# A change to a kernel

A Trainium2 kernel in raw Bass. Each change is traced through the code before it is run; then its result is given, and at the end why.

## The inputs

From the reference program:

~~~python
kernel_name = 'mk_xattn_ffn_d1_seqx_r2_6a9774'
~~~

The reference program's inputs, by name, type and shape:

~~~text
x: float32 [8, 512, 2048]
ctx_4096: float32 [8, 512, 2048]
L0_ffn_gate: float32 [8, 16]
L0_ffn_kernel: float32 [2048, 2048]
L0_ffn_bias: float32 [2048]
L0_ffn_lora_A: float32 [16, 32, 2048]
L0_ffn_lora_B: float32 [16, 2048, 32]
L0_ffn_lora_A_shared: float32 [32, 2048]
L0_ffn_lora_B_shared: float32 [2048, 32]
~~~

## The kernel

This version passes the check below. Parts that the changes do not touch are left out, as marked.

~~~python
from contextlib import ExitStack
import concourse.bass as bass
import numpy as np
from concourse import mybir
FP32 = mybir.dt.float32
FP16 = mybir.dt.float16
U32 = mybir.dt.uint32
ALU = mybir.AluOpType
ACT = mybir.ActivationFunctionType
AXX = mybir.AxisListType.X
P = 128
B, L, D = 8, 512, 2048
TT = L // P
GC = 512
GPB = D // GC
NG = B * GPB
CT = GC // P
HALF = L // 2
TOPK = int(2 * np.log(L))
NT = B * TT
KT = D // P
NL, RANK = 16, 32
NLT = NL * RANK // P
EPS = 1e-5
NEG = float(np.float32(-3.0e38))
# ... lines 26 to 31 stand in the diff
def dft_tables():
    n = np.arange(HALF)[:, None].astype(np.float64)
    f = np.arange(P)[None, :].astype(np.float64)
# ... lines 35 to 48 left out
        return np.ascontiguousarray(a.reshape(2, P, 4, P).transpose(1, 0, 2, 3), dtype=dt)
    high = fwd_w.astype(np.float16).astype(np.float64)
    pair = np.stack([lay(high, np.float16), lay(fwd_w - high, np.float16)], axis=1)
    return lay(fwd, np.float32), pair, np.ascontiguousarray(inv, dtype=np.float32)
def ahead(b, g, k):
    c = (g + k) // GPB
    return (b + c if c else b), (g + k) % GPB
def later(b, i):
    return not (isinstance(b, int) and b == 0 and i == 0)
def build(nc, x, ctx, gateT, w, bias, lora_a, lora_bT, lora_as, lora_bsT, fwd_tab, inv_tab, eye, rank_sel, nyq_mask, fwd_pair, out):
# ... lines 59 to 65 stand in the diff
    w_t = w.rearrange("(k p) o -> k p o", p=P)
    w_b = w.rearrange("(b k p) o -> b k p o", p=P, b=B)
    w_pair_b = w_pair.rearrange("a (b k) p o -> a b k p o", b=B)
    with ExitStack() as outer:
        def sb(name, shape, dt=FP32, where=outer):
            return where.enter_context(nc.sbuf_tensor(name, shape, dt))
        def sem(name, where=outer):
            return where.enter_context(nc.semaphore(name))
        ident = sb("ident", [P, P])
        rsb = sb("rsb", [P, TT])
        nbb = sb("nbb", [P, TT])
        rsn = sb("rsn", [P, TT])
        nbn = sb("nbn", [P, TT])
# ... lines 79 to 85 stand in the diff
            ws = sb("ws", [P, 4, D], FP32, st)
            bn = sb("bn", [P, 2 * TT, TT * 6], FP32, st)
            mv = sb("mv", [P, 2 * TT, 2], FP32, st)
            var_eps = sb("var_eps", [P, 2 * TT], FP32, st)
            negmean = sb("negmean", [P, 2 * TT], FP32, st)
            la = sb("la", [P, NLT, D], FP32, st)
            lb = sb("lb", [P, NLT, D], FP32, st)
            las = sb("las", [RANK, D], FP32, st)
# ... lines 94 to 111 stand in the diff
            s_ws_used = sem("s_ws_used", st)
            s_gcol = sem("s_gcol", st)
# ... lines 114 to 118 left out
            s_at_out = sem("s_at_out", st)
            s_bt = sem("s_bt", st)
# ... lines 121 to 136 stand in the diff
                            sp.dma_start(xs[:, k, :], x_g[b, :, k, :]).then_inc(s_xs[k], 16)
                    for k in range(KT):
                        if k >= 4:
                            sp.wait_ge(s_ws_used, k - 3)
# ... lines 141 to 151 stand in the diff
                        src = gateT.rearrange("(k n) b -> n k b", n=P // RANK)[n].partition_broadcast(RANK)
                        pool.dma_start(gcol[n * RANK:(n + 1) * RANK, :, :], src).then_inc(s_gcol, 16)
# ... lines 154 to 156 left out
                    for b, (rs, nb) in enumerate(((rsb, nbb), (rsn, nbn))):
                        cols = slice(b * TT, (b + 1) * TT)
# ... lines 159 to 184 stand in the diff
                        if i >= 4:
                            pe.wait_ge(s_at_out, i - 3)
                        for k in range(NLT):
                            nc.tensor.matmul(ps[:, i % 4, 0:B * RANK], la[:, k, i * P:(i + 1) * P],
# ... lines 189 to 194 stand in the diff
                        for k in range(NLT):
                            last = nc.tensor.matmul(ps[:, 4 + i % 4, :],
                                                    gsel[:, k, 4 * (i // 4):4 * (i // 4) + 4, :].rearrange("p b r -> p (b r)"),
                                                    lb[:, k, (i % 4) * 512:(i % 4 + 1) * 512],
                                                    start=(k == 0), stop=(k == NLT - 1))
                        last.then_inc(s_bt, 1)
                @block.vector
                def _(dve):
                    chain = [0]
                    def link(ins):
                        chain[0] += 1
                        ins.then_inc(s_mine, 1)
                        dve.wait_ge(s_mine, chain[0])
# ... lines 208 to 210 left out
                    dve.wait_ge(s_gcol, 16 * (P // RANK))
                    nc.vector.tensor_tensor(gsel[:, :, :, :].rearrange("p k b r -> p (k b) r"),
                                            gcol[:, :, :].rearrange("p k b -> p (k b)").unsqueeze(2).broadcast_to([P, NLT * B, RANK]),
                                            rsel[:, :].unsqueeze(1).broadcast_to([P, NLT * B, RANK]), ALU.mult).then_inc(s_gsel, 1)
                    for t in range(2 * TT):
                        dve.wait_ge(s_xs[t % TT], 16 * (t // TT + 1))
                        for c in range(TT):
                            last = nc.vector.bn_stats(bn[:, t, 6 * c:6 * c + 6], xs[:, t % TT, c * 512:(c + 1) * 512])
                        last.then_inc(s_xs_used, 1)
                    dve.wait_ge(s_xs_used, 2 * TT)
                    for t in range(2 * TT):
                        last = nc.vector.bn_aggr(mv[:, t, :], bn[:, t, :])
                    last.then_inc(s_mv, 1)
# ... lines 224 to 251 stand in the diff
            it = sb("it", [P, 4, HALF], FP32, st)
            nyq = sb("nyq", [P, 1], FP32, st)
# ... lines 254 to 307 left out
            own = sem("own", st)
# ... lines 309 to 327 left out
            with nc.Block() as block:
                @block.sync
                def _(sp):
                    def load(b, g):
                        cols = slice(g * GC, (g + 1) * GC)
# ... lines 333 to 342 left out
                    def step(b, g, more, lead, rows):
                        n = GPB * b + g
                        if more:
                            sp.wait_ge(z_spec, 4 * n + 8)
                            load(*ahead(b, g, 3))
                        sp.wait_ge(wch_ok, n + 1)
                        sp.wait_ge(wcl_ok, n + 1)
                        half_cols = slice((g % 2) * (D // 2), (g % 2 + 1) * (D // 2))
                        sp.dma_start(w_pair_b[0, b, g // 2, :, half_cols], wch[:, :]).then_inc(s_wst, 16)
                        sp.dma_start(w_pair_b[1, b, g // 2, :, half_cols], wcl).then_inc(s_wst, 16)
                        if lead:
                            sp.wait_ge(s_wst, 32 * n + 32)
                            load_weights(*ahead(b, g, 1))
                        if rows:
                            sp.wait_ge(row_used, n + 1)
                            nb, nt = ahead(b, g, 1)
                            sp.dma_start(xrow[:, :], x_g[nb + 2, :, nt, :]).then_inc(s_xrow, 16)
                        sp.wait_ge(out_add, 4 * n + 4)
                        sp.dma_start(x2_g[b, :, :, g * GC:(g + 1) * GC], xv[:, :, :]).then_inc(s_st, 16)
                        if lead:
                            sp.wait_ge(s_st, 16 * n + 16)
                            load_residual(*ahead(b, g, 1))
# ... lines 365 to 389 left out
                def _(pool):
                    def prepare(b, g):
                        m, k = GPB * b + g, g % 2
                        seen = 16 * (2 * b + g // 2 + 1)
                        pool.wait_ge(s_c[k], seen)
                        pool.wait_ge(s_v, 16 * m + 16)
                        row = vrow[:, :].unsqueeze(1).broadcast_to([P, 2, GC])
                        if later(b, g):
                            pool.wait_ge(v_spec, 4 * m)
                        nc.gpsimd.tensor_tensor(va[:, :, :], cg[:, k, 0:2, :], cg[:, k, 2:4, :], ALU.add).then_inc(v_fold, 1)
                        nc.gpsimd.tensor_tensor(cg[:, k, 0:2, :], cg[:, k, 0:2, :], cg[:, k, 2:4, :], ALU.subtract).then_inc(v_fold, 1)
                        nc.gpsimd.tensor_tensor(zs[:, k, :, :], cg[:, k, 2:4, :], row, ALU.add).then_inc(v_fold, 1)
                        nc.gpsimd.tensor_tensor(cg[:, k, 2:4, :], cg[:, k, 2:4, :], row, ALU.subtract).then_inc(v_fold, 1)
                        if later(b, g):
                            pool.wait_ge(q_spec, 4 * m)
                        pool.wait_ge(q_norm, 4 * m + 4)
                        nc.gpsimd.tensor_tensor(qa[:, :, :], xg[:, k, 0:2, :], xg[:, k, 2:4, :], ALU.add).then_inc(q_fold, 1)
                        nc.gpsimd.tensor_tensor(xg[:, k, 0:2, :], xg[:, k, 0:2, :], xg[:, k, 2:4, :], ALU.subtract).then_inc(q_fold, 1)
# ... lines 408 to 438 left out
                    def step(b, g, more, lead, rows):
                        if more:
                            prepare(*ahead(b, g, 2))
                        if lead:
                            corr_sums(*ahead(b, g, 1))
                        out_sums(b, g)
                        if rows and g == GPB - 1:
                            next_rows(b)
# ... lines 447 to 459 left out
                def _(act):
                    def normalise(b, g):
                        k = g % 2
                        if g == 0 and later(b, g):
                            if not isinstance(b, int) or b > 1:
                                act.wait_ge(rsn_ok, 2 * b - 2)
                            nc.scalar.activation(rsb[:, :], rsn[:, :], ACT.Copy).then_inc(cols_ok, 1)
                            nc.scalar.activation(nbb[:, :], nbn[:, :], ACT.Copy).then_inc(cols_ok, 1)
                            act.wait_ge(cols_ok, 2 * b)
                        act.wait_ge(s_x[k], 16 * (2 * b + g // 2 + 1))
                        for t in range(TT):
                            nc.scalar.activation(xg[:, k, t, :], xg[:, k, t, :], ACT.Identity,
                                                 bias=nbb[:, t:t + 1], scale=rsb[:, t:t + 1]).then_inc(q_norm, 1)
# ... lines 473 to 516 left out
                    def step(b, g, more, lead, far):
                        n = GPB * b + g
                        transposed_out(b, g)
                        if lead:
                            store_spectrum(*ahead(b, g, 1), 1)
                        weights_high(b, g)
                        if lead:
                            corr_to_sbuf(*ahead(b, g, 1))
                        if more:
                            act.wait_ge(oprod, 9 * n + 9)
                            store_spectrum(*ahead(b, g, 2), 0)
                        if lead:
                            exponentials(*ahead(b, g, 1))
                        if far:
                            normalise(*ahead(b, g, 3))
                        if lead:
                            divide_w(*ahead(b, g, 1))
# ... lines 534 to 551 left out
                def _(pe):
                    def forward(bank, kind, src):
                        for k in range(2):
                            last = nc.tensor.matmul(ps[:, bank, :], ft[:, k, kind, :], src[k], start=(k == 0), stop=(k == 1))
                        return last
                    def forward_w(bank, kind, part):
                        for k in range(2):
                            for i, (tab, val) in enumerate(((0, 0), (1, 0), (0, 1))):
                                last = nc.tensor.matmul(ps[:, bank, :], fp[:, tab, k, kind, :], wt[:, val, 2 * part + k, :],
# ... lines 561 to 585 left out
                    def transpose_w(b, g):
                        n = GPB * b + g
                        pe.wait_ge(w_ready, 4 * n + 4)
                        for k in range(4):
                            if later(b, g):
                                pe.wait_ge(out_add, 4 * n - 3 + k)
                            for j in range(CT):
                                last = nc.tensor.transpose(ps[:, 4 + TURN[k], j * P:(j + 1) * P], wd[:, j, k * P:(k + 1) * P], ident[:, :])
# ... lines 594 to 605 left out
                    def correlation(b, g):
                        m = GPB * b + g
                        pe.wait_ge(cp_sum, 2 * m + 2)
                        for j in range(CT):
                            if later(b, g):
                                pe.wait_ge(oprod, 9 * m - (6 if j < 2 else 4))
                            for h in range(2):
                                for i in range(2):
                                    s = 2 * h + i
                                    last = nc.tensor.matmul(ps[:, TURN[j], h * HALF:(h + 1) * HALF], cp[:, s, j * P:(j + 1) * P],
                                                            it[:, s, :], start=(i == 0), stop=(i == 1))
                            last.then_inc(corr_spec, 1)
                    def output(b, g):
# ... lines 619 to 621 left out
                        for t in TURN:
                            if t == 0:
                                pe.wait_ge(op_sum, 6 * n + 6)
                            for s in range(4):
                                last = nc.tensor.matmul(ps[:, 4 + t, :], it[:, s, (t % 2) * P:(t % 2 + 1) * P], op[:, t // 2, s, :],
                                                        start=(s == 0), stop=(s == 3))
                            last.then_inc(out_spec, 1)
                    def step(b, g, more, lead):
                        if lead:
                            q_spectrum(*ahead(b, g, 1))
                        transpose_w(b, g)
                        if lead:
                            z_spectrum(*ahead(b, g, 1))
                        weight_spectra(b, g, lead)
                        if lead:
                            correlation(*ahead(b, g, 1))
                        if more:
                            v_spectrum(*ahead(b, g, 2))
                        output(b, g)
# ... lines 641 to 654 left out
                def _(dve):
# ... lines 656 to 695 left out
                    def out_products(b, g, lead):
                        n, k = GPB * b + g, g % 2
                        dve.wait_ge(z_out, 4 * n + 4)
                        for h in range(2):
# ... lines 700 to 721 left out
                            nc.vector.tensor_tensor(mhi[:, :, :], wl, z_i, ALU.mult).then_inc(oprod, 1)
                        nc.vector.tensor_tensor(op[0:1, 1, ER, :], op[0:1, 1, ER, :], vlast[:, :], ALU.add).then_inc(hi_sum, 1)
                        dve.wait_ge(oprod, 9 * n + 8)
                        nc.vector.tensor_tensor(op[:, 1, OR, :], mhr[:, 0, :], mhr[:, 1, :], ALU.add).then_inc(hi_sum, 1)
                        dve.wait_ge(oprod, 9 * n + 9)
                        nc.vector.tensor_tensor(op[:, 1, OI, :], mhi[:, 0, :], mhi[:, 1, :], ALU.subtract).then_inc(hi_sum, 1)
                    def top_lags(b, g):
                        m = GPB * b + g
                        dve.sem_clear(own)
                        if later(b, g):
                            dve.wait_ge(exp_ok, 4 * m)
                        for j in range(CT):
                            dve.wait_ge(corr_out, 4 * m + j + 1)
                            nc.vector.tensor_tensor(cr[:, j, 0:HALF], eo[:, j, 0:HALF], eo[:, j, HALF:L], ALU.add)
                            nc.vector.tensor_tensor(cr[:, j, HALF:L], eo[:, j, 0:HALF], eo[:, j, HALF:L], ALU.subtract).then_inc(own, 1)
                        for j in range(CT):
                            dve.wait_ge(own, j + 1)
                            nc.vector.max(m16[:, j, 0:8], cr[:, j, :]).then_inc(own, 1)
                        dve.wait_ge(own, 2 * CT)
                        nc.vector.tensor_scalar(nmax[:, :], m16[:, :, 0], -1.0, None, ALU.mult).then_inc(nmax_ok, 1)
                        for j in range(CT):
                            nc.vector.match_replace(eo[:, j, :], m16[:, j, 0:8], cr[:, j, :], NEG).then_inc(own, 1)
                        for j in range(CT):
                            dve.wait_ge(own, 2 * CT + j + 1)
                            nc.vector.max(m16[:, j, 8:16], eo[:, j, :]).then_inc(own, 1)
                        dve.wait_ge(own, 4 * CT)
                        nc.vector.memset(m16[:, :, TOPK:16], NEG).then_inc(own, 1)
                        dve.wait_ge(own, 4 * CT + 1)
                        for j in range(CT):
                            nc.vector.match_replace(eo[:, j, :], m16[:, j, 8:16], eo[:, j, :], NEG).then_inc(own, 1)
                        dve.wait_ge(exp_ok, 4 * m + 4)
                        for j in range(CT):
                            dve.wait_ge(own, 4 * CT + j + 2)
                            nc.vector.scalar_tensor_tensor(out=wd[:, j, :], in0=eo[:, j, :], scalar=NEG, in1=wd[:, j, :],
                                                           op0=ALU.is_le, op1=ALU.mult, accum_out=zsum[:, j:j + 1]).then_inc(own, 1)
                        dve.wait_ge(own, 6 * CT + 1)
                        if later(b, g):
                            dve.wait_ge(w_ready, 4 * m)
                        nc.vector.reciprocal(rz[:, :], zsum[:, :]).then_inc(rz_ok, 1)
                    def add_output(b, g):
                        n = GPB * b + g
                        for i, t in enumerate(TURN):
                            dve.wait_ge(out_spec, 4 * n + i + 1)
                            nc.vector.scalar_tensor_tensor(out=xv[:, t, :], in0=ps[:, 4 + t, :], scalar=1.0 / (WSCALE * TSCALE),
                                                           in1=xv[:, t, :], op0=ALU.mult, op1=ALU.add).then_inc(out_add, 1)
                    def step(b, g, lead, rows):
                        if lead:
                            corr_products_even(*ahead(b, g, 1))
                        w_rest(b, g)
                        if lead:
                            corr_products_odd(*ahead(b, g, 1))
                        if rows:
                            row_statistics(b, g)
                        weights_rest(b, g)
                        out_products(b, g, lead)
                        if lead:
                            top_lags(*ahead(b, g, 1))
                        add_output(b, g)
# ... lines 780 to 782 left out
                    for g in range(GPB):
                        step(0, g, True, True)
                    with dve.Fori(1, B - 2) as b:
                        for g in range(GPB):
                            step(b, g, True, True)
                    for g in range(GPB):
                        step(B - 2, g, True, False)
                    for g in range(GPB):
                        step(B - 1, g, g + 1 < GPB, False)
# ... lines 792 to 804 stand in the diff
            ve2 = sb("ve2", [P, 1], FP32, st)
# ... lines 806 to 815 stand in the diff
            own2 = sem("own2", st)
            ve_ok = sem("ve_ok", st)
# ... lines 818 to 822 left out
            hi_ok = sem("hi_ok", st)
            lo_ok = sem("lo_ok", st)
# ... lines 825 to 831 stand in the diff
                out_t = out.rearrange("b (t p) c -> b p t c", p=P)
                @block.sync
# ... lines 834 to 848 stand in the diff
                        sp.dma_start(w_lo[:, :, cols], w_pair[1, :, :, cols].rearrange("k p o -> p k o")).then_inc(s_w[c], 16)
                    def step(b, t, more):
                        n = TT * b + t
# ... lines 852 to 859 stand in the diff
                        step(0, t, True)
                    with sp.Fori(1, B - 1) as b:
                        for t in range(TT):
                            step(b, t, True)
                    for t in range(TT):
                        step(B - 1, t, t + 2 < TT)
# ... lines 866 to 868 left out
                def _(pool):
                    def prepare(b, t):
                        n = TT * b + t
# ... lines 872 to 913 stand in the diff
                                last = nc.tensor.transpose(ps[:, 4 + q, c * P:(c + 1) * P], h[:, i * P:(i + 1) * P], ident[:, :])
                            last.then_inc(ht_spec, 1)
                    def adapter_in(b, t):
# ... lines 917 to 931 stand in the diff
                        if later(b, t):
                            pe.wait_ge(y_ok, 4 * n)
                        else:
                            pe.wait_ge(s_w[c], 32)
                        cols = slice(c * 512, (c + 1) * 512)
# ... lines 937 to 952 stand in the diff
                        chunk(b, t, 2)
                        chunk(b, t, 3)
# ... lines 955 to 961 stand in the diff
                    with pe.Fori(1, B - 1) as b:
                        for t in range(TT):
                            step(b, t, True)
                    for t in range(TT):
                        step(B - 1, t, t + 1 < TT)
                @block.vector
                def _(dve):
                    def statistics(b, t):
# ... lines 970 to 972 left out
                        for c in range(4):
                            last = nc.vector.bn_stats(bn2[:, c, :], xt[:, k, c * 512:(c + 1) * 512])
                        last.then_inc(own2, 1)
# ... lines 976 to 978 left out
                        nc.vector.tensor_scalar(ve2[:, :], mv2[:, 1:2], EPS, None, ALU.add).then_inc(ve_ok, 1)
                        dve.wait_ge(rp_ok, n + 1)
                        if later(b, t):
                            dve.wait_ge(h_ok, n)
                        nc.vector.tensor_scalar(rs2[:, :], rp2[:, :], HSCALE, None, ALU.mult).then_inc(own2, 1)
                        dve.wait_ge(own2, 3)
                        nc.vector.tensor_scalar(nb2[:, :], mv2[:, 0:1], rs2[:, 0:1], -1.0, ALU.mult, ALU.mult).then_inc(nb_ok, 1)
                    def rest_of_h(b, t):
                        n, k = TT * b + t, t % 2
                        for q in range(4):
                            dve.wait_ge(hi_ok, 4 * n + q + 1)
                            nc.vector.tensor_tensor(h_lo[:, k, 4 * q:4 * q + 4, :], ps[:, 4 + q, :].rearrange("p (c t) -> p c t", t=P),
                                                    h_hi[:, k, 4 * q:4 * q + 4, :], ALU.subtract).then_inc(lo_ok, 1)
                    def adapter(b, t):
                        n = TT * b + t
# ... lines 994 to 1013 stand in the diff
                        finish(b, t, 2)
                        finish(b, t, 3)
# ... lines 1016 to 1021 stand in the diff
                        step(0, t, True)
                    with dve.Fori(1, B - 1) as b:
                        for t in range(TT):
                            step(b, t, True)
                    for t in range(TT):
                        step(B - 1, t, t + 1 < TT)
def kernel(x, ctx_4096, L0_ffn_gate, L0_ffn_kernel, L0_ffn_bias, L0_ffn_lora_A, L0_ffn_lora_B,
# ... lines 1029 to 1034 left out
    arrays = {
# ... lines 1036 to 1039 left out
        "bias": np.ascontiguousarray(L0_ffn_bias),
        "lora_a": np.ascontiguousarray(np.asarray(L0_ffn_lora_A).reshape(NL * RANK, D)),
# ... lines 1042 to 1057 left out
~~~

## The check

Each version is built for the chip and then run in the instruction-level simulator with its race detector on. The run must end, and the outputs must be finite and agree with the reference within bounds. A version can fail by a data race, a semaphore race, a deadlock, NaN or inf, wrong values, a read of memory that it has not written, or a refusal by the build. The simulator fills memory that was never written with NaN and refuses most reads of bytes that still belong to an earlier tile.

## Change 1, to the kernel above

~~~diff
--- before.py
+++ after.py
@@ -26,6 +26,7 @@
 WSCALE = 2.0 ** 14
 TSCALE = 2.0 ** 10
 HSCALE = 1024.0
+AXSCALE = 2.0 ** -21
 ER, EI, OR, OI = range(4)
 TURN = (2, 3, 0, 1)
 assert TT == 4 and GPB == 4 and CT == 4 and 8 < TOPK <= 16
@@ -59,7 +60,7 @@
     x2 = nc.dram_tensor("x2_scratch", [B, L, D + 1024], FP32).ap()[:, :, 0:D]
     beff = nc.dram_tensor("beff_scratch", [B * RANK, D], FP32).ap()
     w_pair = nc.dram_tensor("w_pair_scratch", [2, KT, P, D + 1024], FP16).ap()[:, :, :, 0:D]
-    a_pair = nc.dram_tensor("a_pair_scratch", [2, P, KT * (B + 1) * RANK], FP16).ap()
+    aeff = nc.dram_tensor("aeff_scratch", [B + 1, P, KT * RANK], FP32).ap()
     x_g = x.rearrange("b (t p) c -> b p t c", p=P)
     ctx_g = ctx.rearrange("b (t p) c -> b p t c", p=P)
     x2_g = x2.rearrange("b (t p) c -> b p t c", p=P)
@@ -79,7 +80,9 @@
         half = sb("half", [P, TT])
         w_scale = sb("w_scale", [P, 1])
         w_back = sb("w_back", [P, 1])
-        ax_fix = sb("ax_fix", [P, 1])
+        a_scale = sb("a_scale", [P, 1])
+        b_scale = sb("b_scale", [P, 1])
+        d_back = sb("d_back", [P, 1])
         ps = outer.enter_context(nc.psum_tensor("ps", [P, 8, 512], FP32))
         with ExitStack() as st:
             xs = sb("xs", [P, TT, D], FP32, st)
@@ -94,18 +97,17 @@
             rsel = sb("rsel", [P, RANK], FP32, st)
             gcol = sb("gcol", [P, NLT, B], FP32, st)
             gsel = sb("gsel", [P, NLT, B, RANK], FP32, st)
-            a_t = sb("a_t", [P, KT, B + 1, RANK], FP32, st)
+            bsh = sb("bsh", [RANK, D], FP32, st)
+            a_t = sb("a_t", [P, B + 1, KT, RANK], FP32, st)
             b_t = sb("b_t", [P, 2, D], FP32, st)
-            a_hi = sb("a_hi1", [P, KT, B + 1, RANK], FP16, st)
-            a_lo = sb("a_lo1", [P, KT, B + 1, RANK], FP16, st)
             wmax = sb("wmax", [P, KT], FP32, st)
-            top = sb("top", [P, 2], FP32, st)
-            topall = sb("topall", [P, 2], FP32, st)
-            pow2 = sb("pow2", [P, 2], FP32, st)
-            rpow = sb("rpow", [P, 2], FP32, st)
-            scl = sb("scl", [P, 2], FP32, st)
+            top = sb("top", [P, 4], FP32, st)
+            topall = sb("topall", [P, 4], FP32, st)
+            pow2 = sb("pow2", [P, 4], FP32, st)
+            rpow = sb("rpow", [P, 3], FP32, st)
             s_tab = sem("s_tab", st)
             s_lora = sem("s_lora", st)
+            s_bsh = sem("s_bsh", st)
             s_xs = [sem(f"s_xs{k}", st) for k in range(TT)]
             s_xs_used = sem("s_xs_used", st)
             s_ws = [sem(f"s_ws{k}", st) for k in range(4)]
@@ -121,16 +123,18 @@
             s_bt_out = sem("s_bt_out", st)
             s_top = sem("s_top", st)
             s_topall = sem("s_topall", st)
-            s_scale = sem("s_scale", st)
-            s_ahi = sem("s_ahi", st)
-            s_alo = sem("s_alo", st)
             s_store = sem("s_store", st)
             with nc.Block() as block:
                 @block.sync
                 def _(sp):
                     sp.dma_start(ident[:, :], eye).then_inc(s_tab, 16)
                     sp.dma_start(rsel[:, :], rank_sel).then_inc(s_tab, 16)
+                    sp.dma_start(las[:, :], lora_as).then_inc(s_lora, 16)
+                    sp.dma_start(la[:, :, :], lora_a.rearrange("(k p) i -> p k i", p=P)).then_inc(s_lora, 16)
                     for b in range(2):
+                        if b:
+                            sp.dma_start(lb[:, :, :], lora_bT.rearrange("(k p) o -> p k o", p=P)).then_inc(s_lora, 16)
+                            sp.dma_start(bsh[:, :], lora_bsT).then_inc(s_bsh, 16)
                         for k in range(TT):
                             if b:
                                 sp.wait_ge(s_xs_used, k + 1)
@@ -141,11 +145,9 @@
                         sp.dma_start(ws[:, k % 4, :], w_t[k]).then_inc(s_ws[k % 4], 16)
                     sp.wait_ge(s_bt_out, 8)
                     sp.dma_start(beff.rearrange("(m p) o -> p m o", p=P), b_t[:, :, :]).then_inc(s_store, 16)
-                    sp.wait_ge(s_ahi, 1)
-                    sp.dma_start(a_pair[0], a_hi[:, :, :, :].rearrange("p k b r -> p (k b r)")).then_inc(s_store, 16)
-                    sp.wait_ge(s_alo, 1)
-                    sp.dma_start(a_pair[1], a_lo[:, :, :, :].rearrange("p k b r -> p (k b r)")).then_inc(s_store, 16)
-                    sp.wait_ge(s_store, 48)
+                    sp.wait_ge(s_at_out, KT)
+                    sp.dma_start(aeff.rearrange("b p f -> p b f"), a_t[:, :, :, :].rearrange("p b k r -> p b (k r)")).then_inc(s_store, 16)
+                    sp.wait_ge(s_store, 32)
                 @block.gpsimd
                 def _(pool):
                     for n in range(P // RANK):
@@ -159,26 +161,21 @@
                         nc.gpsimd.tensor_tensor(rs[:, :], var_eps[:, cols], half[:, :], ALU.pow).then_inc(s_rs, 1)
                         pool.wait_ge(s_rs, b + 1)
                         nc.gpsimd.tensor_tensor(nb[:, :], negmean[:, cols], rs[:, :], ALU.mult)
-                    pool.wait_ge(s_top, 2)
+                    pool.wait_ge(s_top, 5)
                     nc.gpsimd.partition_all_reduce(topall[:, :], top[:, :], P, bass.bass_isa.ReduceOp.max).then_inc(s_topall, 1)
                 @block.scalar
                 def _(act):
-                    act.dma_start(la[:, :, :], lora_a.rearrange("(k p) i -> p k i", p=P)).then_inc(s_lora, 16)
-                    act.dma_start(lb[:, :, :], lora_bT.rearrange("(k p) o -> p k o", p=P)).then_inc(s_lora, 16)
-                    act.dma_start(las[:, :], lora_as).then_inc(s_lora, 16)
                     for i in range(KT):
                         act.wait_ge(s_at, i + 1)
-                        nc.scalar.activation(a_t[:, i, :, :], ps[:, i % 4, 0:(B + 1) * RANK].rearrange("p (b r) -> p b r", r=RANK),
+                        nc.scalar.activation(a_t[:, :, i, :], ps[:, i % 4, 0:(B + 1) * RANK].rearrange("p (b r) -> p b r", r=RANK),
                                              ACT.Copy).then_inc(s_at_out, 1)
                     for i in range(8):
                         act.wait_ge(s_bt, i + 1)
                         nc.scalar.activation(b_t[:, i // 4, (i % 4) * 512:(i % 4 + 1) * 512], ps[:, 4 + i % 4, :],
                                              ACT.Copy).then_inc(s_bt_out, 1)
-                    act.wait_ge(s_scale, 1)
-                    nc.scalar.activation(a_hi[:, :, :, :], a_t[:, :, :, :], ACT.Copy, scale=scl[:, 1:2]).then_inc(s_ahi, 1)
                 @block.tensor
                 def _(pe):
-                    pe.wait_ge(s_lora, 48)
+                    pe.wait_ge(s_lora, 32)
                     pe.wait_ge(s_tab, 32)
                     pe.wait_ge(s_gsel, 1)
                     for i in range(KT):
@@ -189,6 +186,7 @@
                                              gsel[:, k, :, :].rearrange("p b r -> p (b r)"), start=(k == 0), stop=(k == NLT - 1))
                         nc.tensor.matmul(ps[:, i % 4, B * RANK:(B + 1) * RANK], las[:, i * P:(i + 1) * P],
                                          ident[0:RANK, 0:RANK], start=True, stop=True).then_inc(s_at, 1)
+                    pe.wait_ge(s_lora, 48)
                     for i in range(8):
                         if i >= 4:
                             pe.wait_ge(s_bt_out, i - 3)
@@ -224,28 +222,34 @@
                     dve.wait_ge(s_mv, 1)
                     nc.vector.tensor_scalar(negmean[:, :], mv[:, :, 0], -1.0, None, ALU.mult)
                     nc.vector.tensor_scalar(var_eps[:, :], mv[:, :, 1], EPS, None, ALU.add).then_inc(s_var, 1)
+                    nc.vector.memset(top[:, 3:4], 0.0).then_inc(s_top, 1)
                     for k in range(KT):
+                        if k == KT // 4:
+                            dve.wait_ge(s_at_out, KT)
+                            nc.vector.tensor_reduce(top[:, 1:2], a_t[:, :, :, :].rearrange("p b k r -> p (b k r)"), AXX, ALU.max,
+                                                    apply_absolute_value=True).then_inc(s_top, 1)
+                            dve.wait_ge(s_bsh, 16)
+                            dve.wait_ge(s_top, 1)
+                            nc.vector.tensor_reduce(top[0:RANK, 3:4], bsh[:, :], AXX, ALU.max, apply_absolute_value=True).then_inc(s_top, 1)
+                        if k == 3 * KT // 4:
+                            dve.wait_ge(s_bt_out, 8)
+                            nc.vector.tensor_reduce(top[:, 2:3], b_t[:, :, :].rearrange("p m o -> p (m o)"), AXX, ALU.max,
+                                                    apply_absolute_value=True).then_inc(s_top, 1)
                         dve.wait_ge(s_ws[k % 4], 16 * (k // 4 + 1))
                         nc.vector.tensor_reduce(wmax[:, k:k + 1], ws[:, k % 4, :], AXX, ALU.max,
                                                 apply_absolute_value=True).then_inc(s_ws_used, 1)
                     dve.wait_ge(s_ws_used, KT)
                     nc.vector.tensor_reduce(top[:, 0:1], wmax[:, :], AXX, ALU.max).then_inc(s_top, 1)
-                    dve.wait_ge(s_at_out, KT)
-                    nc.vector.tensor_reduce(top[:, 1:2], a_t[:, :, :, :].rearrange("p k b r -> p (k b r)"), AXX, ALU.max,
-                                            apply_absolute_value=True).then_inc(s_top, 1)
                     dve.wait_ge(s_topall, 1)
                     link(nc.vector.tensor_scalar(pow2[:, :], topall[:, :], 1e-30, None, ALU.max))
+                    link(nc.vector.tensor_tensor(pow2[:, 2:3], pow2[:, 2:3], pow2[:, 3:4], ALU.max))
                     link(nc.vector.tensor_scalar(pow2[:, :].bitcast(U32), pow2[:, :].bitcast(U32), 0x7F800000, None, ALU.bitwise_and))
-                    link(nc.vector.reciprocal(rpow[:, :], pow2[:, :]))
-                    link(nc.vector.tensor_scalar(scl[:, :], rpow[:, :], 16384.0, None, ALU.mult))
-                    nc.vector.tensor_copy(w_scale[:, :], scl[:, 0:1]).then_inc(s_scale, 1)
+                    link(nc.vector.reciprocal(rpow[:, :], pow2[:, 0:3]))
+                    for k, scale in enumerate((w_scale, a_scale, b_scale)):
+                        nc.vector.tensor_scalar(scale[:, :], rpow[:, k:k + 1], 16384.0, None, ALU.mult)
                     link(nc.vector.tensor_scalar(w_back[:, :], pow2[:, 0:1], 1.0 / (16384.0 * HSCALE), None, ALU.mult))
-                    link(nc.vector.tensor_scalar(ax_fix[:, :], scl[:, 0:1], pow2[:, 1:2], 1.0 / 16384.0, ALU.mult, ALU.mult))
-                    dve.wait_ge(s_ahi, 1)
-                    nc.vector.scalar_tensor_tensor(out=a_lo[:, :, :, :].rearrange("p k b r -> p (k b r)"),
-                                                   in0=a_t[:, :, :, :].rearrange("p k b r -> p (k b r)"), scalar=scl[:, 1:2],
-                                                   in1=a_hi[:, :, :, :].rearrange("p k b r -> p (k b r)"),
-                                                   op0=ALU.mult, op1=ALU.subtract).then_inc(s_alo, 1)
+                    link(nc.vector.tensor_scalar(d_back[:, :], pow2[:, 1:2], pow2[:, 2:3], 1.0 / (16384.0 ** 2 * HSCALE * AXSCALE),
+                                                 ALU.mult, ALU.mult))
         with ExitStack() as st:
             ft = sb("ft", [P, 2, 4, P], FP32, st)
             fp = sb("fp", [P, 2, 2, 4, P], FP16, st)
@@ -792,13 +796,16 @@
         with ExitStack() as st:
             w_hi = sb("w_hi", [P, KT, D], FP16, st)
             w_lo = sb("w_lo", [P, KT, D], FP16, st)
-            a_hi = sb("a_hi", [P, KT, B + 1, RANK], FP16, st)
-            a_lo = sb("a_lo", [P, KT, B + 1, RANK], FP16, st)
+            a_f = sb("a_f", [P, 2, KT, RANK], FP32, st)
+            a_hi = sb("a_hi", [P, KT, 2, RANK], FP16, st)
+            a_lo = sb("a_lo", [P, KT, 2, RANK], FP16, st)
             xt = sb("xt", [P, 2, D], FP32, st)
             h = sb("h", [P, D], FP32, st)
             h_hi = sb("h_hi", [P, 2, KT, P], FP16, st)
             h_lo = sb("h_lo", [P, 2, KT, P], FP16, st)
-            bcat = sb("bcat", [2 * RANK, D], FP32, st)
+            b_f = sb("b_f", [4 * RANK, D], FP32, st)
+            b_hi = sb("b_hi", [4 * RANK, D], FP16, st)
+            b_lo = sb("b_lo", [2 * RANK, D], FP16, st)
             brow = sb("brow", [P, D], FP32, st)
             bn2 = sb("bn2", [P, 4, 6], FP32, st)
             mv2 = sb("mv2", [P, 2], FP32, st)
@@ -806,10 +813,13 @@
             rp2 = sb("rp2", [P, 1], FP32, st)
             rs2 = sb("rs2", [P, 1], FP32, st)
             nb2 = sb("nb2", [P, 1], FP32, st)
-            ax = sb("ax", [P, 2 * RANK], FP32, st)
-            axT = sb("axT", [2 * RANK, P], FP32, st)
+            ax = sb("ax", [P, 2, 2 * RANK], FP32, st)
+            axT = sb("axT", [4 * RANK, P], FP16, st)
             s_row = sem("s_row", st)
-            s_b = sem("s_b", st)
+            s_brow = sem("s_brow", st)
+            s_ab = sem("s_ab", st)
+            ab_hi = sem("ab_hi", st)
+            ab_lo = sem("ab_lo", st)
             s_w = [sem(f"s_w{k}", st) for k in range(4)]
             s_xt = [sem(f"s_xt{k}", st) for k in range(2)]
             s_out = [sem(f"s_out{k}", st) for k in range(2)]
@@ -825,7 +835,10 @@
             ax_spec = sem("ax_spec", st)
             ax_ok = sem("ax_ok", st)
             axt_spec = sem("axt_spec", st)
-            axt_ok = sem("axt_ok", st)
+            axt_hi = sem("axt_hi", st)
+            axt_lo = sem("axt_lo", st)
+            d_spec = sem("d_spec", st)
+            d_ok = sem("d_ok", st)
             y_spec = sem("y_spec", st)
             y_ok = sem("y_ok", st)
             with nc.Block() as block:
@@ -834,15 +847,17 @@
                 def _(sp):
                     def load(b, t):
                         sp.dma_start(xt[:, t % 2, :], x2_g[b, :, t, :]).then_inc(s_xt[t % 2], 16)
-                    def load_b(b):
-                        sp.dma_start(bcat[0:RANK, :], beff[bass.ts(b, RANK), :]).then_inc(s_b, 16)
+                    def load_ab(b):
+                        sp.dma_start(a_f[:, 0, :, :].rearrange("p k r -> p (k r)"), aeff[b]).then_inc(s_ab, 16)
+                        for k in (0, 2 * RANK):
+                            sp.dma_start(b_f[k:k + RANK, :], beff[bass.ts(b, RANK), :]).then_inc(s_ab, 16)
                     load(0, 0)
+                    load_ab(0)
+                    sp.dma_start(a_f[:, 1, :, :].rearrange("p k r -> p (k r)"), aeff[B]).then_inc(s_row, 16)
+                    for k in (RANK, 3 * RANK):
+                        sp.dma_start(b_f[k:k + RANK, :], lora_bsT).then_inc(s_row, 16)
+                    sp.dma_start(brow[:, :], bias.partition_broadcast(P)).then_inc(s_brow, 16)
                     load(0, 1)
-                    sp.dma_start(brow[:, :], bias.partition_broadcast(P)).then_inc(s_row, 16)
-                    sp.dma_start(bcat[RANK:2 * RANK, :], lora_bsT).then_inc(s_row, 16)
-                    sp.dma_start(a_hi[:, :, :, :].rearrange("p k b r -> p (k b r)"), a_pair[0]).then_inc(s_row, 16)
-                    sp.dma_start(a_lo[:, :, :, :].rearrange("p k b r -> p (k b r)"), a_pair[1]).then_inc(s_row, 16)
-                    load_b(0)
                     for c in range(4):
                         cols = slice(c * 512, (c + 1) * 512)
                         sp.dma_start(w_hi[:, :, cols], w_pair[0, :, :, cols].rearrange("k p o -> p k o")).then_inc(s_w[c], 16)
@@ -852,8 +867,9 @@
                         sp.wait_ge(y_ok, 4 * n + 4)
                         sp.dma_start(out_t[b, :, t, :], xt[:, t % 2, :]).then_inc(s_out[t % 2], 16)
                         if more:
-                            if t == TT - 1:
-                                load_b(b + 1)
+                            if t == 0 and not (isinstance(b, int) and b == B - 1):
+                                sp.wait_ge(ab_lo, 2 * b + 2)
+                                load_ab(b + 1)
                             sp.wait_ge(s_out[t % 2], 16 * (2 * b + t // 2 + 1))
                             load(*ahead(b, t, 2))
                     for t in range(TT):
@@ -872,42 +888,71 @@
                         pool.wait_ge(ve_ok, n + 1)
                         nc.gpsimd.tensor_tensor(rp2[:, :], ve2[:, :], half[:, 0:1], ALU.pow).then_inc(rp_ok, 1)
                         pool.wait_ge(h_ok, n + 1)
+                        if not later(b, t):
+                            pool.wait_ge(s_brow, 16)
                         nc.gpsimd.tensor_tensor(xt[:, t % 2, :], xt[:, t % 2, :], brow[:, :], ALU.add).then_inc(bias_ok, 1)
-                    pool.wait_ge(s_row, 64)
-                    with pool.Fori(0, B) as b:
+                    for t in range(TT):
+                        prepare(0, t)
+                    with pool.Fori(1, B) as b:
                         for t in range(TT):
                             prepare(b, t)
                 @block.scalar
                 def _(act):
-                    def prepare(b, t):
+                    def normalise(b, t):
                         n, k = TT * b + t, t % 2
                         act.wait_ge(s_xt[k], 16 * (2 * b + t // 2 + 1))
                         act.wait_ge(nb_ok, n + 1)
                         if later(b, t):
                             act.wait_ge(ht_spec, 4 * n)
                         nc.scalar.activation(h[:, :], xt[:, k, :], ACT.Identity, bias=nb2[:, 0:1], scale=rs2[:, 0:1]).then_inc(h_ok, 1)
+                    def high_of_h(b, t):
+                        n, k = TT * b + t, t % 2
                         if later(b, t) and later(b, t - 1):
                             act.wait_ge(y_spec, 4 * n - 4)
                         for q in range(4):
                             act.wait_ge(ht_spec, 4 * n + q + 1)
                             nc.scalar.activation(h_hi[:, k, 4 * q:4 * q + 4, :], ps[:, 4 + q, :].rearrange("p (c t) -> p c t", t=P),
                                                  ACT.Copy).then_inc(hi_ok, 1)
+                    def high_of_ax(b, t):
+                        n = TT * b + t
                         act.wait_ge(axt_spec, n + 1)
                         if later(b, t):
-                            act.wait_ge(y_spec, 4 * n)
-                        nc.scalar.activation(axT[:, :], ps[0:2 * RANK, 5, 0:P], ACT.Copy).then_inc(axt_ok, 1)
+                            act.wait_ge(d_spec, 4 * n)
+                        nc.scalar.activation(axT[:, :], ps[:, 5, 0:P], ACT.Copy).then_inc(axt_hi, 1)
+                    def high_of_ab(b):
+                        act.wait_ge(s_ab, 48 * b + 48)
+                        if later(b, 0):
+                            act.wait_ge(ax_spec, TT * b)
+                        nc.scalar.activation(a_hi[:, :, :, :].rearrange("p k s r -> p s k r"), a_f[:, :, :, :], ACT.Copy,
+                                             scale=a_scale[:, 0:1]).then_inc(ab_hi, 1)
+                        if later(b, 0):
+                            act.wait_ge(d_spec, 4 * TT * b)
+                        nc.scalar.activation(b_hi[:, :], b_f[:, :], ACT.Copy, scale=b_scale[:, 0:1]).then_inc(ab_hi, 1)
+                    def step(b, t, more):
+                        high_of_ax(b, t)
+                        if more:
+                            normalise(*ahead(b, t, 1))
+                            if t == TT - 1:
+                                high_of_ab(b + 1)
+                            high_of_h(*ahead(b, t, 1))
+                    normalise(0, 0)
+                    act.wait_ge(s_row, 48)
+                    high_of_ab(0)
+                    high_of_h(0, 0)
                     for t in range(TT):
-                        prepare(0, t)
-                    with act.Fori(1, B) as b:
+                        step(0, t, True)
+                    with act.Fori(1, B - 1) as b:
                         for t in range(TT):
-                            prepare(b, t)
+                            step(b, t, True)
+                    for t in range(TT):
+                        step(B - 1, t, t + 1 < TT)
                 @block.tensor
                 def _(pe):
                     def transposes(b, t):
                         n = TT * b + t
                         pe.wait_ge(h_ok, n + 1)
                         if later(b, t):
-                            pe.wait_ge(axt_ok, n)
+                            pe.wait_ge(d_ok, 4 * n)
                         for q in range(4):
                             for c in range(4):
                                 i = 4 * q + c
@@ -917,15 +962,14 @@
                         n, k = TT * b + t, t % 2
                         pe.wait_ge(hi_ok, 4 * n + 4)
                         pe.wait_ge(lo_ok, 4 * n + 4)
-                        bank = ps[:, 4, 0:2 * RANK]
-                        for s, own in enumerate((True, False)):
-                            dst = bank[:, s * RANK:(s + 1) * RANK]
-                            for i in range(KT):
-                                def a_of(a):
-                                    return a[:, i, bass.ds(b, 1), :].squeeze(1) if own else a[:, i, B, :]
-                                nc.tensor.matmul(dst, h_hi[:, k, i, :], a_of(a_hi), start=(i == 0), stop=False)
-                                nc.tensor.matmul(dst, h_hi[:, k, i, :], a_of(a_lo), start=False, stop=False)
-                                last = nc.tensor.matmul(dst, h_lo[:, k, i, :], a_of(a_hi), start=False, stop=(i == KT - 1))
+                        if t == 0:
+                            pe.wait_ge(ab_lo, 2 * b + 1)
+                        dst = ps[:, 4, 0:2 * RANK]
+                        for i in range(KT):
+                            high, rest = (a[:, i, :, :].rearrange("p s r -> p (s r)") for a in (a_hi, a_lo))
+                            nc.tensor.matmul(dst, h_hi[:, k, i, :], high, start=(i == 0), stop=False)
+                            nc.tensor.matmul(dst, h_hi[:, k, i, :], rest, start=False, stop=False)
+                            last = nc.tensor.matmul(dst, h_lo[:, k, i, :], high, start=False, stop=(i == KT - 1))
                         last.then_inc(ax_spec, 1)
                     def chunk(b, t, c):
                         n, k = TT * b + t, t % 2
@@ -937,16 +981,24 @@
                         for i in range(KT):
                             nc.tensor.matmul(ps[:, c, :], h_hi[:, k, i, :], w_hi[:, i, cols], start=(i == 0), stop=False)
                             nc.tensor.matmul(ps[:, c, :], h_hi[:, k, i, :], w_lo[:, i, cols], start=False, stop=False)
-                            nc.tensor.matmul(ps[:, c, :], h_lo[:, k, i, :], w_hi[:, i, cols], start=False, stop=False)
-                        if c == 0:
-                            pe.wait_ge(ax_ok, n + 1)
-                            nc.tensor.matmul(ps[0:2 * RANK, 5, 0:P], ax[:, :], ident[:, :], start=True, stop=True).then_inc(axt_spec, 1)
-                            pe.wait_ge(axt_ok, n + 1)
-                            pe.wait_ge(s_b, 16 * b + 16)
-                        nc.tensor.matmul(ps[:, c, :], axT[:, :], bcat[:, cols], start=False, stop=True).then_inc(y_spec, 1)
+                            last = nc.tensor.matmul(ps[:, c, :], h_lo[:, k, i, :], w_hi[:, i, cols], start=False, stop=(i == KT - 1))
+                            if c == 0 and i == KT // 2:
+                                pe.wait_ge(ax_ok, n + 1)
+                                nc.tensor.transpose(ps[:, 5, 0:P], ax[:, :, :].rearrange("p s r -> p (s r)"), ident[:, :]).then_inc(axt_spec, 1)
+                        last.then_inc(y_spec, 1)
+                    def adapter_out(b, t):
+                        n = TT * b + t
+                        pe.wait_ge(axt_lo, n + 1)
+                        if t == 0:
+                            pe.wait_ge(ab_lo, 2 * b + 2)
+                        for c in range(4):
+                            cols = slice(c * 512, (c + 1) * 512)
+                            nc.tensor.matmul(ps[:, 4 + c, :], axT[:, :], b_hi[:, cols], start=True, stop=False)
+                            nc.tensor.matmul(ps[:, 4 + c, :], axT[0:2 * RANK, :], b_lo[:, cols], start=False, stop=True).then_inc(d_spec, 1)
                     def step(b, t, more):
                         nxt = ahead(b, t, 1)
                         chunk(b, t, 0)
+                        adapter_out(b, t)
                         chunk(b, t, 1)
                         if more:
                             transposes(*nxt)
@@ -955,7 +1007,6 @@
                         if more:
                             adapter_in(*nxt)
                     transposes(0, 0)
-                    pe.wait_ge(s_row, 64)
                     adapter_in(0, 0)
                     for t in range(TT):
                         step(0, t, True)
@@ -994,20 +1045,48 @@
                         dve.wait_ge(ax_spec, n + 1)
                         if later(b, t):
                             dve.wait_ge(axt_spec, n)
-                        nc.vector.tensor_scalar(ax[:, :], ps[:, 4, 0:2 * RANK], ax_fix[:, 0:1], None, ALU.mult).then_inc(ax_ok, 1)
+                        nc.vector.tensor_scalar(ax[:, :, :], ps[:, 4, 0:2 * RANK].unsqueeze(1).broadcast_to([P, 2, 2 * RANK]), AXSCALE,
+                                                None, ALU.mult).then_inc(ax_ok, 1)
+                    def rest_of_ax(b, t):
+                        n, rows = TT * b + t, slice(2 * RANK, 4 * RANK)
+                        dve.wait_ge(axt_hi, n + 1)
+                        nc.vector.tensor_tensor(axT[rows, :], ps[rows, 5, 0:P], axT[rows, :], ALU.subtract).then_inc(axt_lo, 1)
+                    def rest_of_ab(b):
+                        dve.wait_ge(ab_hi, 2 * b + 1)
+                        for s in range(2):
+                            last = nc.vector.scalar_tensor_tensor(out=a_lo[:, :, s, :], in0=a_f[:, s, :, :], scalar=a_scale[:, 0:1],
+                                                                  in1=a_hi[:, :, s, :], op0=ALU.mult, op1=ALU.subtract)
+                        last.then_inc(ab_lo, 1)
+                        dve.wait_ge(ab_hi, 2 * b + 2)
+                        nc.vector.scalar_tensor_tensor(out=b_lo[:, :], in0=b_f[0:2 * RANK, :], scalar=b_scale[0:2 * RANK, 0:1],
+                                                       in1=b_hi[0:2 * RANK, :], op0=ALU.mult, op1=ALU.subtract).then_inc(ab_lo, 1)
+                    def add_adapter(b, t):
+                        n, k = TT * b + t, t % 2
+                        for c in range(4):
+                            dve.wait_ge(d_spec, 4 * n + c + 1)
+                            cols = slice(c * 512, (c + 1) * 512)
+                            nc.vector.scalar_tensor_tensor(out=xt[:, k, cols], in0=ps[:, 4 + c, :], scalar=d_back[:, 0:1],
+                                                           in1=xt[:, k, cols], op0=ALU.mult, op1=ALU.add).then_inc(d_ok, 1)
                     def finish(b, t, c):
                         n, k = TT * b + t, t % 2
                         if c == 0:
                             dve.wait_ge(bias_ok, n + 1)
                         dve.wait_ge(y_spec, 4 * n + c + 1)
+                        if c:
+                            dve.wait_ge(d_ok, 4 * n + c + 1)
                         cols = slice(c * 512, (c + 1) * 512)
                         nc.vector.scalar_tensor_tensor(out=xt[:, k, cols], in0=ps[:, c, :], scalar=w_back[:, 0:1], in1=xt[:, k, cols],
                                                        op0=ALU.mult, op1=ALU.add).then_inc(y_ok, 1)
                     def step(b, t, more):
-                        nxt = ahead(b, t, 1)
+                        n, nxt = TT * b + t, ahead(b, t, 1)
                         if more:
                             statistics(*nxt)
+                        rest_of_ax(b, t)
                         finish(b, t, 0)
+                        dve.wait_ge(y_ok, 4 * n + 1)
+                        add_adapter(b, t)
+                        if more and t == TT - 1:
+                            rest_of_ab(b + 1)
                         finish(b, t, 1)
                         if more:
                             rest_of_h(*nxt)
@@ -1016,6 +1095,7 @@
                         if more:
                             adapter(*nxt)
                     statistics(0, 0)
+                    rest_of_ab(0)
                     rest_of_h(0, 0)
                     adapter(0, 0)
                     for t in range(TT):
~~~

### Trace

1. The diff, in order.
 - AXSCALE is added. `a_pair` becomes `aeff` (DRAM, FP32); `ax_fix` becomes `a_scale`, `b_scale`, `d_back`.
 - First block, memory: `bsh` is new, `a_t` is [P, B+1, KT, RANK], `top`/`topall`/`pow2` have 4 columns, `rpow` 3; `a_hi1`, `a_lo1`, `scl` go.
 - First block, SP: `las` and `la`, later `lb`, go to SP on `s_lora`; `bsh` goes on `s_bsh`; `aeff` is stored.
 - First block, other engines: PE waits `s_lora` 32, then 48; Pool waits `s_top` 5; DVE gains reduces at k = 4 and 12.
 - Last block, memory: `a_f`, `b_f`, `b_hi`, `b_lo`, duplicated `ax`, FP16 `axT`, new semaphores.
 - Last block, code: `load_ab`, `high_of_ab`, `rest_of_ab`, `rest_of_ax`, `adapter_out` on banks 4 to 7, `add_adapter`.

2. Space. First block: `xs`, `ws`, `la`, `lb` at 32 KiB each, `las` and `bsh` 8 each, `a_t` 18, `b_t` 16, `gsel` 4: about 182 KiB. Last block: 128 for `w_hi`/`w_lo`, 16 `xt`, 8 `h`, 16 `h_hi`/`h_lo`, 8 `b_f`, 8 `b_hi`+`b_lo`, 8 `brow`, 4 `a_f`, 4 `a_hi`+`a_lo`: 200 KiB and under 2 more, while the old adapter buffers took more. Both fit.

3. `s_lora`. SP issues `sp.dma_start(las...)` and `sp.dma_start(la...)`, each `.then_inc(s_lora, 16)`, then `xs` for b = 0 with no wait. At b = 1 it issues `lb` on `s_lora` before the first `sp.wait_ge(s_xs_used, k + 1)`. All three may be in flight together. PE's first wait is `pe.wait_ge(s_lora, 32)`, after which it reads `la` and `las`. Which increments can make 32? `las` 16 + `la` 16 is the intended pair, but `las` 16 + `lb` 16, or partial counts of all three, reach it too. Before the change the wait was 48, the sum of all three.

4. Does anything order `lb` after `la`? The other PE waits are `s_tab` 32 and `s_gsel`, which concern `ident`, `rsel` and `gcol`. The four intervening `xs` DMAs have no completion waits on SP. The Trainium skill's DMA page says completion is not FIFO per issuing engine, and that two DMAs in flight sharing a semaphore can let a wait pass early through the later one's engine counts. Thus the 32 can be met with part of `la` missing. The later 48 is the full sum and is sound; `bsh` has its own semaphore.

5. `s_top`. Increments are memset, `a_t` reduce, `bsh` reduce, `b_t` reduce, `wmax` reduce: 5, matching Pool. `dve.wait_ge(s_top, 1)` follows the memset and the `a_t` reduce on the same engine; VectorE is strict FIFO by the skill, so value 1 is the memset. The rows of `top[:, 3:4]` beyond 32 hold the memset's zero.

6. Deadlock in the first block? DVE at k = 4 waits `s_at_out` 16, which needs `la`, `las`, `gsel`; `gsel` comes earlier on DVE. At k = 12 it waits `s_bt_out` 8, needing `lb`, issued ahead of the `ws` loop. SP's ws waits follow DVE's `s_ws_used`. No cycle.

7. Scales. D carries 1024 · 2^14/pa · 2^-21 · 2^14/pb, and `d_back` holds pa·pb/(2^28 · 2^10 · 2^-21). They cancel. `pow2[:, 2:3]` takes the larger of the `b_t` and `bsh` maxima under `link`, so every `b_f` row uses one scale.

8. `load_ab`. Three DMAs give 48 per b, and `high_of_ab` waits 48b + 48. The next load waits `ab_lo` 2b + 2, reached only after the preceding 48b + 48 was consumed. b = 0: 48; b = 7: 384, loaded at (6, 0). At b = 7 the integer test stops the load. `s_row` has one `a_f` and two `b_f` DMAs, 48, awaited in full. No overlap of groups here.

9. Reuse of `a_hi`/`b_hi`. ACT waits `ax_spec` 4b, then `d_spec` 16b, before overwriting. For b = 1 these are 4 and 16, the ends of `adapter_in(0, 3)` and `adapter_out(0, 3)`. DVE writes `a_lo` and `b_lo` after `ab_hi`, so it inherits both. PE reads new values after `ab_lo` 2b + 1 and 2b + 2.

10. Banks 4 to 7. `adapter_in` writes bank 4 after `lo_ok`; DVE reads it before `ax_ok`; the transpose writes bank 5 after `ax_ok`; ACT reads it, then DVE after `axt_hi`; `adapter_out` starts after `axt_lo`. The next `transposes` waits `d_ok` 4n, so tile 1 waits 4 and tile 31 waits 124. No two engines meet in a bank.

11. `axT`. ACT writes all 128 rows after `d_spec` 4n; DVE replaces rows 64 to 127 with the residual after `axt_hi`; both inputs start at partition 64. `b_hi` rows are beff, bs, beff, bs, so 128 rows give high plus rest, and `axT[0:64]` with `b_lo` gives the third term.

12. Cycle in the last block? At t = 3, DVE does `rest_of_ax`, `finish` 0, `add_adapter`, then `rest_of_ab(b+1)`, which waits ACT's `high_of_ab`; that needs `d_spec` 16(b+1), already produced by `adapter_out`, and `normalise(next)`, whose `nb_ok` DVE gave earlier in the step. It closes. SP's `y_ok` 4n + 4 follows all four `d_ok` through `finish`'s own waits.

13. Weighing: only step 3 stays open. The ambiguity of `s_lora` 32 rests on the program's order, with `lb` outstanding beside `la` and no ordering wait on any schedule. Its consequence would be a read of `la` before it lands, but the wait itself is met first. The forecast is a semaphore race reported at `pe.wait_ge(s_lora, 32)`; the remaining doubt is whether the detector treats same-queue DMA increments as ordered.

Verdict before the run: it fails with a semaphore race (chance of passing: 21 in 100).

### Result

The version failed with a semaphore race.

~~~text
SemaphoreRace: PE (I-174) waits for semaphore $101 s_lora >= 32, which can be met by SP (I-54) (incremented it to 16), SP (I-55) (incremented it to 32) and also by SP (I-55) (incremented it to 32), SP (I-60) (incremented it to 48): on hardware the wait may pass after either.
~~~

## Trying a fix

Step 3 found it: PE (I-174) is `pe.wait_ge(s_lora, 32)`; SP I-54 and I-55 are `las` and `la`, and I-60 is `lb`, the uncounted 16 that reaches 48. `lb` needs a count of its own, keeping PE's early start without `lb`.

~~~diff
--- before.py
+++ after.py
@@ -109,4 +109,5 @@
             s_lora = sem("s_lora", st)
             s_bsh = sem("s_bsh", st)
+            s_lb = sem("s_lb", st)
             s_xs = [sem(f"s_xs{k}", st) for k in range(TT)]
             s_xs_used = sem("s_xs_used", st)
@@ -134,5 +135,5 @@
                     for b in range(2):
                         if b:
-                            sp.dma_start(lb[:, :, :], lora_bT.rearrange("(k p) o -> p k o", p=P)).then_inc(s_lora, 16)
+                            sp.dma_start(lb[:, :, :], lora_bT.rearrange("(k p) o -> p k o", p=P)).then_inc(s_lb, 16)
                             sp.dma_start(bsh[:, :], lora_bsT).then_inc(s_bsh, 16)
                         for k in range(TT):
@@ -187,5 +188,5 @@
                         nc.tensor.matmul(ps[:, i % 4, B * RANK:(B + 1) * RANK], las[:, i * P:(i + 1) * P],
                                          ident[0:RANK, 0:RANK], start=True, stop=True).then_inc(s_at, 1)
-                    pe.wait_ge(s_lora, 48)
+                    pe.wait_ge(s_lb, 16)
                     for i in range(8):
                         if i >= 4:
~~~

After the patch `s_lora` totals 32, exactly the sum of `las` and `la`, and `s_lb` totals 16 from `lb` alone, so each PE wait takes the whole of its semaphore. The patch adds one semaphore, scoped to the first block, and no buffer or dependency cycle. The remaining risk is a second fault in the rewritten last block; its `s_ab`, `s_row`, `ab_lo` and `d_ok` counts agree on recount, so a pass is likely. Chance of passing: 86 in 100.

The patched version passed the check.

The run confirms that the race is gone and that no other fault shows; the patched version was not run on a chip. The patch cures the fault: SP still issues `lb` at the same place, and PE still starts on `las` and `la` without it. It costs one semaphore and gives up no part of the change. No other printed place needs the same repair.

## Why change 1 failed

An increment that a wait did not count is harmless when it is ordered after the wait, or after the increments that the wait counted; the one for `lb` was ordered after neither. The Trainium skill's DMA page says that completion is not FIFO per issuing engine, and that DMAs sharing a semaphore can satisfy an early wait through the later one's engine counts.

Before the change, PE's only wait on `s_lora` was 48, the full sum. On a chip, by that page, the failing version could run matmuls on stale `las` or `la`; this was not run.

The trace in hindsight. The deciding steps are 3 and 4, and both hold. Step 3 spells out `las` plus `lb`, which leaves `la` unlanded, and step 13 names only that consequence. The message's second pair is `la` plus `lb`, by SP's printed order with the four `xs` loads between, and it leaves `las` unlanded. The result settles step 13's doubt: at this wait the detector does not take the increments of SP's DMAs on `s_lora` as ordered. The patched version differs from the failing one only in this semaphore, so its pass also bears out the trace's other closures, such as the five `s_top` increments, `s_ab` up to 384 and the waits of `transposes` on `d_ok` up to 124.

To carry over. When a wait on a semaphore shared by several DMAs covers only some of them, check whether the increment of each other DMA is ordered after the wait, or after the increments that the wait counts; if neither holds, the smaller count does not say which loads have landed.
